# A change to a kernel

A Trainium2 kernel in Tile. Each change is traced through the code before it is run; then its result is given, and at the end why.

## The inputs

From the reference program:

~~~python
kernel_name = 'mk_perceiver_d1_seqx_r2_e246e9'
~~~

The reference program's inputs, by name, type and shape:

~~~text
x: float32 [8, 64, 512]
ctx_1024: float32 [8, 1601, 512]
L0_xattn_Wq: float32 [512, 512]
L0_xattn_bq: float32 [512]
L0_xattn_Wk: float32 [512, 512]
L0_xattn_bk: float32 [512]
L0_xattn_Wv: float32 [512, 512]
L0_xattn_bv: float32 [512]
L0_xattn_Wo: float32 [512, 512]
L0_xattn_bo: float32 [512]
L0_attn_Wk: float32 [512, 64]
L0_attn_Wv: float32 [512, 64]
L0_attn_Wq: float32 [8, 512, 64]
L0_attn_Wp: float32 [512, 512]
L0_attn_bp: float32 [512]
L0_ffn_rW: float32 [512, 8]
L0_ffn_rb: float32 [8]
L0_ffn_W1: float32 [8, 512, 2048]
L0_ffn_b1: float32 [8, 2048]
L0_ffn_W2: float32 [8, 2048, 512]
L0_ffn_b2: float32 [8, 512]
L0_ffn_sW1: float32 [2, 512, 2048]
L0_ffn_sb1: float32 [2, 2048]
L0_ffn_sW2: float32 [2, 2048, 512]
L0_ffn_sb2: float32 [2, 512]
~~~

## The kernel

This version passes the check below.

~~~python
from contextlib import ExitStack
import numpy as np
import concourse.bass as bass
import concourse.tile as tile
from concourse import mybir
from concourse.masks import make_identity
from concourse._compat import with_exitstack
F32 = mybir.dt.float32
U32 = mybir.dt.uint32
AF = mybir.ActivationFunctionType
ALU = mybir.AluOpType
AX = mybir.AxisListType
PSUM = bass.MemoryType.PSUM
P = 128
B, SQ, E = 8, 64, 512
SKV = 1601
NT = B * SQ
NTT = NT // P
NC = E // P
H1, HD1 = 16, 32
NG = H1 // 4
NP1 = H1 // 2
H2, HD2 = 8, 64
NP2 = H2 // 2
NEXP, NSH = 8, 2
HID = 2048
NHC = HID // P
EPS = 1e-5
NEG = -1e30
SEC = 512
CAPS = (256, 192, 160, 144, 128, 128, 128, 128)
OFFS = tuple(sum(CAPS[:k]) for k in range(NEXP))
TOT = sum(CAPS)
NOV = 6
ROWS = -(-(TOT + NOV * P) // P) * P
I32 = mybir.dt.int32
@with_exitstack
def perceiver_kernel(
    ctx: ExitStack,
    tc: tile.TileContext,
    x, ctxT, wqT, wkT, wvT, woT, bq, bk, bv, bo,
    aWk, aWv, aWq, aWp, abp,
    rW, rb, W1, b1, W2, b2, sW1, sb1, sW2, sb2,
    out,
):
    nc = tc.nc
    const = ctx.enter_context(tc.tile_pool(name="const", bufs=1))
    big = ctx.enter_context(tc.tile_pool(name="big", bufs=1))
    lnp = ctx.enter_context(tc.tile_pool(name="lnp", bufs=2))
    ident = const.tile([P, P], F32, name="ident")
    make_identity(nc, ident)
    eps_t = const.tile([P, 1], F32, name="eps_t")
    nc.vector.memset(eps_t, EPS)
    one_t = const.tile([P, 1], F32, name="one_t")
    nc.vector.memset(one_t, 1.0)
    res = big.tile([P, NTT, E], F32, name="res")
    nc.sync.dma_start(out=res, in_=x.rearrange("(tt p) e -> p tt e", p=P))
    def bias_cols(src, n, name):
        t = const.tile([P, n], F32, name=name)
        nc.scalar.dma_start(out=t, in_=src)
        return t
    def bias_row(src, n, name):
        t = const.tile([P, n], F32, name=name)
        nc.scalar.dma_start(out=t, in_=src.partition_broadcast(P))
        return t
    def load_w(pool, src, name):
        t = pool.tile([P, NC, src.shape[1]], F32, name=name)
        nc.scalar.dma_start(out=t, in_=src.rearrange("(c p) f -> p c f", p=P))
        return t
    def layernorm(tt, xn=None):
        st = lnp.tile([P, 6], F32, name="ln_st")
        nc.vector.bn_stats(st, res[:, tt, :])
        mv = lnp.tile([P, 2], F32, name="ln_mv")
        nc.vector.bn_aggr(mv, st)
        rs = lnp.tile([P, 1], F32, name="ln_rs")
        nc.scalar.activation(rs, mv[:, 1:2], AF.Sqrt, bias=eps_t)
        nc.vector.reciprocal(rs, rs)
        if xn is None:
            xn = lnp.tile([P, E], F32, name="ln_xn")
        nc.vector.tensor_scalar(xn, res[:, tt, :], mv[:, 0:1], rs, ALU.subtract, ALU.mult)
        return xn
    def transposed(xnT, tt, xn, pool, tag):
        pt = pool.tile([P, NC, P], F32, tag=tag, name=f"pt_{tag}")
        for c in range(NC):
            nc.tensor.transpose(pt[:, c, :], xn[:, c * P : (c + 1) * P], ident)
        nc.scalar.copy(xnT[:, :, tt * P : (tt + 1) * P], pt)
    with ExitStack() as ph:
        wp = ph.enter_context(tc.tile_pool(name="xw", bufs=1))
        cxp = ph.enter_context(tc.tile_pool(name="cx", bufs=3))
        kvp = ph.enter_context(tc.tile_pool(name="kv", bufs=2))
        atp = ph.enter_context(tc.tile_pool(name="at", bufs=2))
        tmp = ph.enter_context(tc.tile_pool(name="xt", bufs=3))
        accp = ph.enter_context(tc.tile_pool(name="acc", bufs=2))
        ps_kv = ph.enter_context(tc.tile_pool(name="ps_kv", bufs=3, space=PSUM))
        ps_s = ph.enter_context(tc.tile_pool(name="ps_s", bufs=3, space=PSUM))
        ps_o = ph.enter_context(tc.tile_pool(name="ps_o", bufs=1, space=PSUM))
        wk = load_w(wp, wkT, "wk")
        wv = load_w(wp, wvT, "wv")
        bk_t = bias_cols(bk, NC, "bk_t")
        bq_t = bias_cols(bq, NC, "bq_t")
        wq = load_w(wp, wqT, "wq")
        bv_t = bias_cols(bv, NC, "bv_t")
        bo_t = bias_row(bo, E, "bo_t")
        wo = load_w(wp, woT, "wo")
        secs = [(b, s0, min(SEC, SKV - s0)) for b in range(B) for s0 in range(0, SKV, SEC)]
        kv = {}
        attn = {}
        accs = {}
        def chunks(n):
            return [(c, min(P, n - c * P)) for c in range((n + P - 1) // P)]
        def kv_units(i):
            b, s0, n = secs[i]
            cx = cxp.tile([P, NC, SEC], F32, name="cx")
            nc.sync.dma_start(
                out=cx[:, :, :n], in_=ctxT[b, :, s0 : s0 + n].rearrange("(c p) s -> p c s", p=P)
            )
            kT = kvp.tile([P, NG, SEC], F32, name="kT")
            v = kvp.tile([P, SEC // P, NP1, 65], F32, name="v")
            kv[i] = (kT, v)
            def k_unit(g):
                ps = ps_kv.tile([P, SEC], F32, tag="kv", name="ps_k")
                for c in range(NC):
                    nc.tensor.matmul(
                        ps[:, :n], wk[:, c, g * P : (g + 1) * P], cx[:, c, :n],
                        start=c == 0, stop=c == NC - 1,
                    )
                nc.scalar.activation(kT[:, g, :n], ps[:, :n], AF.Identity, bias=bk_t[:, g : g + 1])
            def v_unit(t, w):
                ps = ps_kv.tile([P, E], F32, tag="kv", name="ps_v")
                for c in range(NC):
                    nc.tensor.matmul(
                        ps[:w], cx[:, c, t * P : t * P + w], wv[:, c, :],
                        start=c == 0, stop=c == NC - 1,
                    )
                nc.scalar.copy(v[:w, t, :, 0:64], ps[:w].rearrange("p (h d) -> p h d", d=64))
                nc.gpsimd.memset(v[:w, t, :, 64:65], 1.0)
            units = [lambda g=g: k_unit(g) for g in range(NG)]
            units += [lambda t=t, w=w: v_unit(t, w) for t, w in chunks(n)]
            return units
        qT = wp.tile([P, NG, NT], F32, name="qT")
        qbd = [wp.tile([P, NG, 4 * SQ], F32, name=f"qbd{j}") for j in range(2)]
        for t in qbd:
            nc.gpsimd.memset(t, 0.0)
        def score_units(i):
            b, s0, n = secs[i]
            kT, _ = kv[i]
            q = qbd[b % 2]
            if s0 == 0:
                for j in range(4):
                    nc.gpsimd.tensor_copy(
                        q[32 * j : 32 * j + 32, :, j * SQ : (j + 1) * SQ],
                        qT[32 * j : 32 * j + 32, :, b * SQ : (b + 1) * SQ],
                    )
            at = atp.tile([P, SEC // P, H1 * SQ], F32, name="at")
            attn[i] = at
            def unit(t, w, h):
                ps = ps_s.tile([P, 2, 4 * SQ], F32, tag="s", name="ps_s")
                for g in range(2):
                    nc.tensor.matmul(
                        ps[:w, g, :], kT[:, 2 * h + g, t * P : t * P + w], q[:, 2 * h + g, :],
                        start=True, stop=True,
                    )
                ps2 = ps[:w].rearrange("p g q -> p (g q)")
                neg = tmp.tile([P, 512], F32, name="neg")
                nc.scalar.activation(neg[:w], ps2, AF.Relu, scale=-1.0)
                pos = tmp.tile([P, 512], F32, name="pos")
                nc.scalar.activation(pos[:w], ps2, AF.Relu)
                nc.scalar.activation(neg[:w], neg[:w], AF.Identity, bias=one_t[:w])
                nc.vector.reciprocal(neg[:w], neg[:w])
                nc.gpsimd.tensor_add(at[:w, t, h * 512 : (h + 1) * 512], pos[:w], neg[:w])
            return [lambda t=t, w=w, h=h: unit(t, w, h) for t, w in chunks(n) for h in range(2)]
        tails = []
        def out_units(i):
            b, s0, n = secs[i]
            at, (_, v) = attn.pop(i), kv.pop(i)
            if s0 == 0:
                accs[b] = accp.tile([P, NP1, 65], F32, name="acc_o")
            acc = accs[b]
            cs = chunks(n)
            bank = {}
            def unit(p):
                half = p // 4
                if p % 4 == 0:
                    bank[half] = ps_o.tile([P, 4, 65], F32, tag=f"o{half}", name=f"ps_o{half}")
                ps = bank[half]
                for t, w in cs:
                    nc.tensor.matmul(
                        ps[:, p % 4, :], at[:w, t, p * P : (p + 1) * P], v[:w, t, p, :],
                        start=t == 0, stop=t == cs[-1][0],
                    )
                if p % 4 == 3:
                    dst = acc[:, half * 4 : half * 4 + 4, :]
                    if s0 == 0:
                        nc.vector.tensor_copy(dst, ps)
                    else:
                        nc.vector.tensor_add(dst, ps, dst)
                if p == NP1 - 1 and s0 + n == SKV:
                    tails.append(lambda: finish(b))
            return [lambda p=p: unit(p) for p in range(NP1)]
        ctT = {}
        def finish(b):
            acc = accs.pop(b)
            rec = accp.tile([P, NP1, 1], F32, name="rec")
            nc.vector.reciprocal(rec, acc[:, :, 64:65])
            cn = accp.tile([P, NP1, 64], F32, name="cn")
            nc.vector.tensor_tensor(cn, acc[:, :, 0:64], rec.to_broadcast([P, NP1, 64]), ALU.mult)
            pt = ps_kv.tile([P, NG, P], F32, tag="kv", name="pt_o")
            for g in range(NG):
                nc.tensor.transpose(
                    pt[:, g, :], cn[:, 2 * g : 2 * g + 2, :].rearrange("p a d -> p (a d)"), ident
                )
            if b % 2 == 0:
                ctT[b // 2] = accp.tile([P, NG, P], F32, name="ctT")
            dst = ctT[b // 2]
            for j in range(4):
                r = slice(32 * j, 32 * j + 32)
                c0 = (j % 2) * SQ
                nc.vector.tensor_tensor(
                    dst[r, :, (b % 2) * SQ : (b % 2 + 1) * SQ],
                    pt[r, :, c0 : c0 + SQ],
                    bv_t[r].rearrange("p (g o) -> p g o", o=1).to_broadcast([32, NG, SQ]),
                    ALU.add,
                )
            if b % 2:
                tails.append(lambda: project(b // 2))
        def project(tt):
            c = ctT.pop(tt)
            ps = ps_kv.tile([P, E], F32, tag="kv", name="ps_wo")
            for g in range(NG):
                nc.tensor.matmul(ps, c[:, g, :], wo[:, g, :], start=g == 0, stop=g == NG - 1)
            nc.vector.tensor_add(res[:, tt, :], ps, res[:, tt, :])
        for u in kv_units(0):
            u()
        xnT = big.tile([P, NC, NT], F32, name="xnT")
        for tt in range(NTT):
            transposed(xnT, tt, layernorm(tt), ps_kv, "kv")
            nc.gpsimd.tensor_add(res[:, tt, :], res[:, tt, :], bo_t)
        for g in range(NG):
            ps = ps_kv.tile([P, NT], F32, tag="kv", name="ps_q")
            for c in range(NC):
                nc.tensor.matmul(
                    ps, wq[:, c, g * P : (g + 1) * P], xnT[:, c, :], start=c == 0, stop=c == NC - 1
                )
            nc.vector.tensor_scalar(
                qT[:, g, :], ps, bq_t[:, g : g + 1], float(1.0 / np.sqrt(HD1)), ALU.add, ALU.mult
            )
        for i in range(len(secs) + 2):
            streams = []
            if i + 1 < len(secs):
                streams.append(kv_units(i + 1))
            if i < len(secs):
                streams.append(score_units(i))
            if 0 <= i - 1 < len(secs):
                streams.append(out_units(i - 1))
            ready, tails[:] = list(tails), []
            order = sorted(
                ((k + 0.5) / len(s), n, k) for n, s in enumerate(streams) for k in range(len(s))
            )
            for j, (_, n, k) in enumerate(order):
                streams[n][k]()
                if j == len(order) // 2:
                    for u in ready:
                        u()
                    ready = []
            for u in ready:
                u()
        while tails:
            tails.pop(0)()
    w1p = ctx.enter_context(tc.tile_pool(name="w1", bufs=5))
    w2p = ctx.enter_context(tc.tile_pool(name="w2", bufs=5))
    NQ = 4
    QW = HID // NQ
    def load_quarter(a, bb, e, q):
        w1t = w1p.tile([P, NC, QW], F32, name="w1t")
        nc.sync.dma_start(
            out=w1t,
            in_=a[bass.ds(e, 1), :, q * QW : (q + 1) * QW].rearrange("o (c p) f -> p (o c) f", p=P),
        )
        w2t = w2p.tile([P, QW // P, E], F32, name="w2t")
        nc.sync.dma_start(
            out=w2t,
            in_=bb[bass.ds(e, 1), q * QW : (q + 1) * QW, :].rearrange("o (c p) d -> p (o c) d", p=P),
        )
        return w1t, w2t
    dram = ctx.enter_context(tc.tile_pool(name="slots", bufs=1, space=bass.MemoryType.DRAM))
    xs = dram.tile([ROWS, E], F32, name="xs")
    ys_d = dram.tile([ROWS, E], F32, name="ys_d")
    b1_t = const.tile([P, NSH, NHC], F32, name="b1_t")
    nc.scalar.dma_start(out=b1_t, in_=sb1)
    zero = const.tile([P, E], F32, name="zero")
    nc.gpsimd.memset(zero, 0.0)
    for t in (xs, ys_d):
        nc.gpsimd.dma_start(
            out=t.rearrange("(n p) e -> p n e", p=P),
            in_=zero.rearrange("p (o e) -> p o e", o=1).to_broadcast([P, ROWS // P, E]),
        )
    b2_t = const.tile([NSH + NEXP, E], F32, name="b2_t")
    nc.scalar.dma_start(out=b2_t[0:NSH, :], in_=sb2)
    nc.scalar.dma_start(out=b2_t[NSH:, :], in_=b2)
    rw_t = load_w(const, rW, "rw_t")
    rb_t = bias_row(rb, NEXP, "rb_t")
    with ExitStack() as ph:
        wp = ph.enter_context(tc.tile_pool(name="aw", bufs=1))
        sp = ph.enter_context(tc.tile_pool(name="as", bufs=2))
        ps_a = ph.enter_context(tc.tile_pool(name="ps_a", bufs=4, space=PSUM))
        ps_b = ph.enter_context(tc.tile_pool(name="ps_b", bufs=2, space=PSUM))
        wq = load_w(wp, aWq, "awq")
        wk = load_w(wp, aWk, "awk")
        wv = load_w(wp, aWv, "awv")
        abp_t = bias_row(abp, E, "abp_t")
        wpj = load_w(wp, aWp, "awp")
        ahead = [load_quarter(sW1, sW2, q // NQ, q % NQ) for q in range(5)]
        mask = wp.tile([P, 1, SQ], F32, name="mask")
        nc.gpsimd.memset(mask, 0.0)
        for j in range(2):
            m = mask[j * SQ : (j + 1) * SQ, 0, :]
            nc.gpsimd.affine_select(
                out=m, in_=m, compare_op=ALU.is_ge, fill=NEG, base=0,
                pattern=[[-1, SQ]], channel_multiplier=1,
            )
        xnT = big.tile([P, NC, NT], F32, name="xnT")
        for tt in range(NTT):
            transposed(xnT, tt, layernorm(tt), ps_a, "a")
            nc.gpsimd.tensor_add(res[:, tt, :], res[:, tt, :], abp_t)
        kT = wp.tile([HD2, NT], F32, name="akT")
        ps = ps_a.tile([P, NT], F32, tag="a", name="ps_ak")
        for c in range(NC):
            nc.tensor.matmul(ps[:HD2], wk[:, c, :], xnT[:, c, :], start=c == 0, stop=c == NC - 1)
        nc.vector.tensor_copy(kT, ps[:HD2])
        qh = wp.tile([HD2, B, H2, SQ], F32, name="aqh")
        for f in range(NC):
            ps = ps_a.tile([P, B, SQ], F32, tag="a", name="ps_aq")
            for c in range(NC):
                nc.tensor.matmul(
                    ps.rearrange("p b q -> p (b q)"), wq[:, c, f * P : (f + 1) * P], xnT[:, c, :],
                    start=c == 0, stop=c == NC - 1,
                )
            for j in range(2):
                nc.scalar.mul(
                    qh[:, :, 2 * f + j, :], ps[j * HD2 : (j + 1) * HD2], float(E ** -0.5)
                )
        v = wp.tile([SQ, B, HD2], F32, name="av")
        ps = ps_a.tile([P, B, HD2], F32, tag="a", name="ps_av")
        for b in range(B):
            for c in range(NC):
                nc.tensor.matmul(
                    ps[:SQ, b, :], xnT[:, c, b * SQ : (b + 1) * SQ], wv[:, c, :],
                    start=c == 0, stop=c == NC - 1,
                )
        nc.vector.tensor_copy(v, ps[:SQ])
        oT = wp.tile([P, NP2, NT], F32, name="aoT")
        def scores(tt):
            ps = ps_b.tile([P, 2 * NP2, SQ], F32, tag="b", name="ps_as")
            for bb in range(2):
                b = 2 * tt + bb
                for p in range(NP2):
                    nc.tensor.matmul(
                        ps[:, bb * NP2 + p, :],
                        qh[:, b, 2 * p : 2 * p + 2, :].rearrange("d h q -> d (h q)"),
                        kT[:, b * SQ : (b + 1) * SQ],
                        start=True, stop=True,
                    )
            shape = [P, 2 * NP2, SQ]
            s = sp.tile(shape, F32, name="s")
            nc.vector.tensor_tensor(s, ps, mask.to_broadcast(shape), ALU.add)
            mx = sp.tile([P, 2 * NP2, 1], F32, name="mx")
            nc.vector.tensor_reduce(mx, s, AX.X, ALU.max)
            nc.vector.tensor_tensor(s, s, mx.to_broadcast(shape), ALU.subtract)
            nc.scalar.activation(s, s, AF.Exp)
            sm = sp.tile([P, 2 * NP2, 1], F32, name="sm")
            nc.vector.tensor_reduce(sm, s, AX.X, ALU.add)
            nc.vector.reciprocal(sm, sm)
            nc.vector.tensor_tensor(s, s, sm.to_broadcast(shape), ALU.mult)
            return s
        def values(tt, s):
            for bb in range(2):
                b = 2 * tt + bb
                pt = ps_a.tile([P, NP2, P], F32, tag="a", name="pt_a")
                for p in range(NP2):
                    nc.tensor.transpose(pt[:SQ, p, :], s[:, bb * NP2 + p, :], ident)
                aT = sp.tile([SQ, H2 * SQ], F32, name="aT")
                nc.scalar.copy(aT, pt[:SQ].rearrange("p a r -> p (a r)"))
                po = ps_a.tile([P, NP2, 2, SQ], F32, tag="a", name="po_a")
                nc.tensor.matmul(
                    po[:HD2].rearrange("p a j q -> p (a j q)"), v[:, b, :], aT, start=True, stop=True
                )
                for j in range(2):
                    nc.vector.tensor_copy(
                        oT[j * HD2 : (j + 1) * HD2, :, b * SQ : (b + 1) * SQ], po[:HD2, :, j, :]
                    )
            ps = ps_a.tile([P, E], F32, tag="a", name="ps_ap")
            for p in range(NP2):
                nc.tensor.matmul(
                    ps, oT[:, p, tt * P : (tt + 1) * P], wpj[:, p, :],
                    start=p == 0, stop=p == NP2 - 1,
                )
            nc.vector.tensor_add(res[:, tt, :], ps, res[:, tt, :])
        pending = scores(0)
        for tt in range(NTT):
            nxt = scores(tt + 1) if tt + 1 < NTT else None
            values(tt, pending)
            pending = nxt
    gp = ctx.enter_context(tc.tile_pool(name="gate", bufs=1))
    hp = ctx.enter_context(tc.tile_pool(name="hid", bufs=3))
    xgp = ctx.enter_context(tc.tile_pool(name="xg", bufs=2))
    yp = ctx.enter_context(tc.tile_pool(name="yo", bufs=2))
    b1p = ctx.enter_context(tc.tile_pool(name="b1e", bufs=2))
    gat = ctx.enter_context(tc.tile_pool(name="gat", bufs=4))
    ps_h = ctx.enter_context(tc.tile_pool(name="ps_h", bufs=4, space=PSUM))
    ps_y = ctx.enter_context(tc.tile_pool(name="ps_y", bufs=1, space=PSUM))
    iota = gp.tile([P, NEXP], F32, name="iota")
    nc.gpsimd.iota(
        iota, pattern=[[1, NEXP]], base=0, channel_multiplier=0,
        allow_small_or_imprecise_dtypes=True,
    )
    ones = gp.tile([P, P], F32, name="ones")
    nc.gpsimd.memset(ones, 1.0)
    tri = gp.tile([P, P], F32, name="tri")
    nc.gpsimd.affine_select(
        out=tri, in_=ones, compare_op=ALU.is_gt, fill=0.0, base=0,
        pattern=[[1, P]], channel_multiplier=-1,
    )
    cap_t = gp.tile([P, NEXP], F32, name="cap_t")
    off_t = gp.tile([P, NEXP], F32, name="off_t")
    for k in range(NEXP):
        nc.gpsimd.memset(cap_t[:, k : k + 1], float(CAPS[k]))
        nc.gpsimd.memset(off_t[:, k : k + 1], float(OFFS[k]))
    xnT = big.tile([P, NC, NT], F32, name="xnT")
    xn = big.tile([P, NTT, E], F32, name="xn")
    for tt in range(NTT):
        transposed(xnT, tt, layernorm(tt, xn[:, tt, :]), ps_h, "h")
    NE = NSH + NEXP
    psg = ps_h.tile([P, NTT, NEXP], F32, tag="h", name="ps_g")
    for tt in range(NTT):
        for c in range(NC):
            nc.tensor.matmul(
                psg[:, tt, :], xnT[:, c, tt * P : (tt + 1) * P], rw_t[:, c, :],
                start=c == 0, stop=c == NC - 1,
            )
    gates = gp.tile([P, NTT, NEXP], F32, name="gates")
    nc.vector.tensor_tensor(
        gates, psg, rb_t.rearrange("p (o e) -> p o e", o=1).to_broadcast([P, NTT, NEXP]), ALU.add
    )
    top = gp.tile([P, NTT, 8], F32, name="top")
    idx = gp.tile([P, NTT, 8], U32, name="idx")
    for tt in range(NTT):
        nc.vector.max(top[:, tt, :], gates[:, tt, :])
        nc.vector.max_index(idx[:, tt, :], top[:, tt, :], gates[:, tt, :])
    idxf = gp.tile([P, NTT, 2], F32, name="idxf")
    nc.vector.tensor_copy(idxf, idx[:, :, 0:2])
    picks = gp.tile([P, 3, NTT, NEXP], F32, name="picks")
    iota_b = iota.rearrange("p (o e) -> p o e", o=1).to_broadcast([P, NTT, NEXP])
    for j in range(2):
        nc.vector.tensor_tensor(
            picks[:, j], iota_b, idxf[:, :, j : j + 1].to_broadcast([P, NTT, NEXP]), ALU.is_equal
        )
    nc.vector.tensor_add(picks[:, 2], picks[:, 0], picks[:, 1])
    pr = gp.tile([P, NTT, 2], F32, name="pr")
    wt = gp.tile([P, NTT, NE], F32, name="wt")
    def probabilities():
        nc.vector.tensor_tensor(
            pr, top[:, :, 0:2], top[:, :, 0:1].to_broadcast([P, NTT, 2]), ALU.subtract
        )
        nc.scalar.activation(pr, pr, AF.Exp)
        den = gp.tile([P, NTT, 1], F32, name="den")
        nc.vector.tensor_reduce(den, pr, AX.X, ALU.add)
        nc.vector.reciprocal(den, den)
        nc.vector.tensor_tensor(pr, pr, den.to_broadcast([P, NTT, 2]), ALU.mult)
        nc.vector.memset(wt[:, :, 0:NSH], 1.0 / NSH)
        sel = gp.tile([P, 2, NTT, NEXP], F32, name="sel")
        for j in range(2):
            nc.vector.tensor_tensor(
                sel[:, j], picks[:, j], pr[:, :, j : j + 1].to_broadcast([P, NTT, NEXP]), ALU.mult
            )
        nc.vector.tensor_add(wt[:, :, NSH:], sel[:, 0], sel[:, 1])
    probabilities()
    slot_i = gp.tile([P, 2, NTT], I32, name="slot_i")
    ord_i = gp.tile([P, NEXP], I32, name="ord_i")
    ovx_i = gp.tile([P, NOV + 1], I32, name="ovx_i")
    def row(t, n):
        return t.rearrange("p (o e) -> p o e", o=1).to_broadcast([P, n, NEXP])
    def route():
        both = picks[:, 2].rearrange("p t e -> p (t e)")
        pc = ps_h.tile([P, 2, NTT, NEXP], F32, tag="h", name="ps_c")
        nc.tensor.matmul(pc[:, 0].rearrange("p t e -> p (t e)"), tri, both, start=True, stop=True)
        nc.tensor.matmul(pc[:, 1].rearrange("p t e -> p (t e)"), ones, both, start=True, stop=True)
        before = gp.tile([P, NTT + 1, NEXP], F32, name="before")
        nc.vector.memset(before[:, 0, :], 0.0)
        for tt in range(NTT):
            nc.vector.tensor_add(before[:, tt + 1, :], before[:, tt, :], pc[:, 1, tt, :])
        rank = gp.tile([P, NTT, NEXP], F32, name="rank")
        nc.vector.tensor_add(rank, pc[:, 0], before[:, 0:NTT, :])
        count = before[:, NTT, :]
        key = gp.tile([P, NEXP], F32, name="key")
        nc.vector.scalar_tensor_tensor(key, count, float(NEXP), iota, ALU.mult, ALU.subtract)
        skey = gp.tile([P, 8], F32, name="skey")
        sidx = gp.tile([P, 8], U32, name="sidx")
        nc.vector.max(skey, key)
        nc.vector.max_index(sidx, skey, key)
        nc.vector.tensor_copy(ord_i, sidx)
        ordf = gp.tile([P, NEXP], F32, name="ordf")
        nc.vector.tensor_copy(ordf, sidx)
        shape = [P, NEXP, NEXP]
        place = gp.tile(shape, F32, name="place")
        nc.vector.tensor_tensor(
            place, ordf.rearrange("p (k o) -> p k o", o=1).to_broadcast(shape), row(iota, NEXP),
            ALU.is_equal,
        )
        work = gp.tile(shape, F32, name="work")
        cnt_k = gp.tile([P, NEXP], F32, name="cnt_k")
        nc.vector.tensor_tensor(work, place, row(count, NEXP), ALU.mult)
        nc.vector.tensor_reduce(cnt_k, work, AX.X, ALU.add)
        over = gp.tile([P, NEXP], F32, name="over")
        nc.vector.tensor_tensor(over, cnt_k, cap_t, ALU.subtract)
        nb = gp.tile([P, NEXP], F32, name="nb")
        nc.vector.tensor_single_scalar(nb, over, 0.0, op=ALU.is_gt)
        for m in (P, 2 * P):
            nc.vector.scalar_tensor_tensor(nb, over, float(m), nb, ALU.is_gt, ALU.add)
        upto = gp.tile([P, NEXP + 1], F32, name="upto")
        nc.vector.memset(upto[:, 0:1], 0.0)
        for k in range(NEXP):
            nc.vector.tensor_add(upto[:, k + 1 : k + 2], upto[:, k : k + 1], nb[:, k : k + 1])
        far_k = gp.tile([P, NEXP], F32, name="far_k")
        nc.vector.scalar_tensor_tensor(
            far_k, upto[:, 0:NEXP], float(P), cap_t, ALU.mult, ALU.subtract
        )
        nc.vector.tensor_scalar_add(far_k, far_k, float(TOT))
        by_e = {}
        for name, src in (("cap", cap_t), ("off", off_t), ("far", far_k)):
            nc.vector.tensor_tensor(
                work, place, src.rearrange("p (k o) -> p k o", o=1).to_broadcast(shape), ALU.mult
            )
            by_e[name] = gp.tile([P, NEXP], F32, name=f"{name}_e")
            nc.vector.tensor_reduce(
                by_e[name], work.rearrange("p k e -> p e k"), AX.X, ALU.add
            )
        near = gp.tile([P, NTT, NEXP], F32, name="near")
        nc.vector.tensor_tensor(near, rank, row(by_e["cap"], NTT), ALU.is_lt)
        nc.vector.tensor_sub(by_e["off"], by_e["off"], by_e["far"])
        nc.vector.tensor_tensor(near, near, row(by_e["off"], NTT), ALU.mult)
        nc.vector.tensor_tensor(rank, rank, row(by_e["far"], NTT), ALU.add)
        nc.vector.tensor_add(rank, rank, near)
        slot = gp.tile([P, 2, NTT, NEXP], F32, name="slot")
        for j in range(2):
            nc.vector.tensor_mul(slot[:, j], picks[:, j], rank)
        slot_f = gp.tile([P, 2, NTT], F32, name="slot_f")
        nc.vector.tensor_reduce(slot_f, slot, AX.X, ALU.add)
        nc.vector.tensor_copy(slot_i, slot_f)
        ovx = gp.tile([P, NOV + 1], F32, name="ovx")
        for j in range(NOV):
            nc.vector.tensor_single_scalar(nb, upto[:, 0:NEXP], float(j), op=ALU.is_le)
            nc.vector.scalar_tensor_tensor(
                over, upto[:, 1 : NEXP + 1], float(j), nb, ALU.is_gt, ALU.mult
            )
            nc.vector.tensor_mul(over, over, ordf)
            nc.vector.tensor_reduce(ovx[:, j : j + 1], over, AX.X, ALU.add)
        nc.vector.tensor_copy(ovx[:, NOV : NOV + 1], upto[:, NEXP : NEXP + 1])
        nc.vector.tensor_copy(ovx_i, ovx)
        for tt in range(NTT):
            for j in range(2):
                nc.gpsimd.indirect_dma_start(
                    out=xs[:, :],
                    out_offset=bass.IndirectOffsetOnAxis(ap=slot_i[:, j, tt : tt + 1], axis=0),
                    in_=xn[:, tt, :], in_offset=None,
                )
    def add_biases():
        pw = ps_h.tile([P, NTT, P], F32, tag="h", name="ps_wt")
        for tt in range(NTT):
            nc.tensor.transpose(pw[:NE, tt, :], wt[:, tt, :], ident)
        wT = gp.tile([NE, NTT, P], F32, name="wT")
        nc.vector.tensor_copy(wT, pw[:NE])
        for tt in range(NTT):
            ps = ps_h.tile([P, E], F32, tag="h", name="ps_b2")
            nc.tensor.matmul(ps, wT[:, tt, :], b2_t, start=True, stop=True)
            nc.vector.tensor_add(res[:, tt, :], ps, res[:, tt, :])
    outT = out.rearrange("(tt p) e -> tt p e", p=P)
    banks = [0]
    def bank(shape):
        t = ps_y.tile([P, E], F32, tag=f"y{banks[0] % 4}", name="y")
        banks[0] += 1
        n = int(np.prod(shape[1:]))
        t = t[:, :n]
        return t if len(shape) == 2 else t.rearrange("p (a b) -> p a b", a=shape[1])
    class Shared:
        def __init__(self, e):
            self.e = e
            self.w = {}
        def weights(self, q):
            if q not in self.w:
                k = self.e * NQ + q
                self.w[q] = ahead[k] if k < len(ahead) else load_quarter(sW1, sW2, self.e, q)
            return self.w[q]
        n = NT
        x = xnT
        def start(self):
            pass
        def bias(self, hc):
            return b1_t[:, self.e, hc : hc + 1]
        def second(self, hc, hT):
            if hc == 0:
                self.y = [bank([P, E]) for _ in range(NTT)]
            w2t = self.w[hc // (NHC // NQ)][1]
            for tt in range(NTT):
                nc.tensor.matmul(
                    self.y[tt], hT[:, tt * P : (tt + 1) * P], w2t[:, hc % (NHC // NQ), :],
                    start=hc == 0, stop=hc == NHC - 1,
                )
                if hc == NHC - 1:
                    nc.vector.scalar_tensor_tensor(
                        res[:, tt, :], self.y[tt], 1.0 / NSH, res[:, tt, :], ALU.mult, ALU.add
                    )
                    if self.e == NSH - 1:
                        nc.sync.dma_start(out=outT[tt], in_=res[:, tt, :])
    class Routed:
        def __init__(self, e, r0, n):
            self.e, self.r0, self.n = e, r0, n
            self.w = {}
            self.parts = [(s, min(P, n - s)) for s in range(0, n, P)]
            self.whole = n % P == 0
            self.b1e = None
        def weights(self, q):
            if self.b1e is None:
                if callable(self.e):
                    self.e = self.e()
                self.b1e = b1p.tile([P, 1, NHC], F32, name="b1e")
                nc.sync.dma_start(out=self.b1e, in_=b1[:, bass.ds(self.e, 1), :])
            if q not in self.w:
                self.w[q] = load_quarter(W1, W2, self.e, q)
            return self.w[q]
        def rows(self, t, s, w):
            return t[self.r0 + s : self.r0 + s + w, :] if isinstance(self.r0, int) else \
                t[bass.ds(self.r0 + s, w), :]
        def start(self):
            self.x = xgp.tile([P, NC, CAPS[0]], F32, name="xgT")
            for s, w in self.parts:
                xg = xgp.tile([P, E], F32, name="xg")
                nc.scalar.dma_start(out=xg[:w], in_=self.rows(xs, s, w))
                pt = ps_h.tile([P, NC, P], F32, tag="h", name="pt_x")
                for c in range(NC):
                    nc.tensor.transpose(pt[:, c, :w], xg[:w, c * P : (c + 1) * P], ident[:w, :w])
                nc.vector.tensor_copy(self.x[:, :, s : s + w], pt[:, :, :w])
            self.x = self.x[:, :, : self.n]
        def bias(self, hc):
            return self.b1e[:, 0, hc : hc + 1]
        def second(self, hc, hT):
            first, last = hc == 0, hc == NHC - 1
            w2t = self.w[hc // (NHC // NQ)][1][:, hc % (NHC // NQ), :]
            if self.whole:
                if first:
                    self.y = [bank([P, E]) for _ in self.parts]
                for y, (s, w) in zip(self.y, self.parts):
                    nc.tensor.matmul(y, hT[:, s : s + w], w2t, start=first, stop=last)
                if last:
                    for y, (s, w) in zip(self.y, self.parts):
                        yo = yp.tile([P, E], F32, name="yo")
                        nc.vector.tensor_copy(yo, y)
                        nc.scalar.dma_start(out=self.rows(ys_d, s, w), in_=yo)
                return
            if first:
                self.y = [bank([P, 2, self.n]) for _ in range(2)]
            for d in range(NC):
                nc.tensor.matmul(
                    self.y[d // 2][:, d % 2, :], w2t[:, d * P : (d + 1) * P], hT[:, : self.n],
                    start=first and d % 2 == 0, stop=last, skip_group_check=True,
                )
            if last:
                self.yT = yp.tile([P, NC, CAPS[1]], F32, name="yT")
                for h in range(2):
                    nc.vector.tensor_copy(self.yT[:, 2 * h : 2 * h + 2, : self.n], self.y[h])
                later.append(self.turn)
        def turn(self):
            for s, w in self.parts:
                pt = ps_h.tile([P, NC, P], F32, tag="h", name="pt_y")
                for d in range(NC):
                    nc.tensor.transpose(pt[:w, d, :], self.yT[:, d, s : s + w], ident)
                yo = yp.tile([P, E], F32, name="yo")
                nc.vector.tensor_copy(yo[:w], pt[:w].rearrange("p c d -> p (c d)"))
                nc.scalar.dma_start(out=self.rows(ys_d, s, w), in_=yo[:w])
    later = []
    def run(blocks, at=None):
        pending = None
        for n, blk in enumerate(blocks):
            for hc in range(NHC):
                w1t = blk.weights(hc // (NHC // NQ))[0]
                if hc == 0 and n == 0:
                    blk.start()
                f = (hc % (NHC // NQ)) * P
                ph = ps_h.tile([P, NT], F32, tag="h", name="ps_h")
                for c in range(NC):
                    nc.tensor.matmul(
                        ph[:, : blk.n], w1t[:, c, f : f + P], blk.x[:, c, :],
                        start=c == 0, stop=c == NC - 1,
                    )
                hT = hp.tile([P, NT], F32, name="hT")
                nc.scalar.activation(hT[:, : blk.n], ph[:, : blk.n], AF.Gelu, bias=blk.bias(hc))
                if pending is not None:
                    pending[0].second(*pending[1:])
                pending = (blk, hc, hT)
                if at and (n, hc) in at:
                    at[n, hc]()
                if hc == 3:
                    while later:
                        later.pop(0)()
                if hc == NHC - 3 and n + 1 < len(blocks):
                    blocks[n + 1].start()
        pending[0].second(*pending[1:])
        while later:
            later.pop(0)()
    def expert_in(t, k):
        return lambda: nc.values_load(
            t[0:1, k : k + 1], engines=[mybir.EngineType.SP], min_val=0, max_val=NEXP - 1,
            skip_runtime_bounds_check_because="an index that max_index gave among eight",
        )
    def combine():
        for tt in range(NTT):
            for j in range(2):
                g = gat.tile([P, E], F32, name="g")
                nc.gpsimd.indirect_dma_start(
                    out=g, out_offset=None, in_=ys_d[:, :],
                    in_offset=bass.IndirectOffsetOnAxis(ap=slot_i[:, j, tt : tt + 1], axis=0),
                )
                nc.vector.scalar_tensor_tensor(
                    res[:, tt, :], g, pr[:, tt, j : j + 1], res[:, tt, :], ALU.mult, ALU.add
                )
    run(
        [Shared(0)] + [Routed(expert_in(ord_i, k), OFFS[k], CAPS[k]) for k in range(NEXP)],
        at={(0, 3): route, (0, NHC // 2): add_biases},
    )
    n_over = nc.values_load(
        ovx_i[0:1, NOV : NOV + 1], min_val=0, max_val=NOV,
        skip_runtime_bounds_check_because="no routing of 512 tokens needs more blocks",
    )
    for j in range(NOV):
        with tc.If(n_over > j):
            run([Routed(expert_in(ovx_i, j), TOT + j * P, P)])
    run([Shared(1)], at={(0, 1): combine})
def kernel(**inputs):
    import concourse.bacc as bacc
    from concourse.bass_utils import run_bass_kernel_spmd
    a = {k: np.asarray(v) for k, v in inputs.items()}
    def cols(v):
        w = v.reshape(v.shape[:-1] + (-1, P))
        return np.moveaxis(w, -1, 0)
    arrays = {
        "x": a["x"].reshape(NT, E),
        "ctxT": a["ctx_1024"].transpose(0, 2, 1),
        "wqT": a["L0_xattn_Wq"].T,
        "wkT": a["L0_xattn_Wk"].T,
        "wvT": a["L0_xattn_Wv"].T,
        "woT": a["L0_xattn_Wo"].T,
        "bq": cols(a["L0_xattn_bq"]),
        "bk": cols(a["L0_xattn_bk"]),
        "bv": cols(a["L0_xattn_bv"]),
        "bo": a["L0_xattn_bo"],
        "aWk": a["L0_attn_Wk"],
        "aWv": a["L0_attn_Wv"],
        "aWq": a["L0_attn_Wq"].transpose(1, 0, 2).reshape(E, H2 * HD2),
        "aWp": a["L0_attn_Wp"],
        "abp": a["L0_attn_bp"],
        "rW": a["L0_ffn_rW"],
        "rb": a["L0_ffn_rb"],
        "W1": a["L0_ffn_W1"],
        "b1": cols(a["L0_ffn_b1"]),
        "W2": a["L0_ffn_W2"],
        "b2": a["L0_ffn_b2"],
        "sW1": a["L0_ffn_sW1"],
        "sb1": cols(a["L0_ffn_sb1"]),
        "sW2": a["L0_ffn_sW2"],
        "sb2": a["L0_ffn_sb2"],
    }
    nc = bacc.Bacc("TRN2", target_bir_lowering=False, num_devices=1)
    feed, args = {}, []
    for name, v in arrays.items():
        v = np.ascontiguousarray(v)
        feed[f"in_{name}_dram"] = v
        args.append(
            nc.dram_tensor(
                f"in_{name}_dram", v.shape, mybir.dt.from_np(v.dtype), kind="ExternalInput"
            ).ap()
        )
    args.append(nc.dram_tensor("out_dram", (NT, E), F32, kind="ExternalOutput").ap())
    with tile.TileContext(nc) as tc:
        perceiver_kernel(tc, *args)
    r = run_bass_kernel_spmd(nc, [feed], core_ids=[0])
    return r.results[0]["out_dram"].reshape(B, SQ, E)
~~~

## The check

Each version is built for the chip and then run in the instruction-level simulator with its race detector on. The run must end, and the outputs must be finite and agree with the reference within bounds. A version can fail by a data race, a semaphore race, a deadlock, NaN or inf, wrong values, a read of memory that it has not written, or a refusal by the build. The simulator fills memory that was never written with NaN and refuses most reads of bytes that still belong to an earlier tile. Tile gives a tile its slot at its first write; tiles of one tag take their slots in the order in which the code first writes them, while other ready work may be reordered; a deadlock over slots is found when the kernel is built.

## Change 1, to the kernel above

~~~diff
--- before.py
+++ after.py
@@ -730,9 +730,11 @@
         ovx_i[0:1, NOV : NOV + 1], min_val=0, max_val=NOV,
         skip_runtime_bounds_check_because="no routing of 512 tokens needs more blocks",
     )
-    for j in range(NOV):
-        with tc.If(n_over > j):
-            run([Routed(expert_in(ovx_i, j), TOT + j * P, P)])
+    with tc.If(n_over > 0):
+        run([Routed(expert_in(ovx_i, 0), TOT, P)])
+        for j in range(1, NOV):
+            with tc.If(n_over > j):
+                run([Routed(expert_in(ovx_i, j), TOT + j * P, P)])
     run([Shared(1)], at={(0, 1): combine})
 def kernel(**inputs):
     import concourse.bacc as bacc
~~~

### Trace

1. The single hunk. The flat loop `for j in range(NOV): with tc.If(n_over > j)` becomes an outer `tc.If(n_over > 0)` holding block 0, with blocks 1..5 as inner `tc.If(n_over > j)`. It touches the register value `n_over`, `ovx_i`, rows of `xs` and `ys_d`, the pools `w1p`, `w2p` (5 bufs), `b1p`, `xgp`, `yp` (2), `hp` (3), `ps_h` (tag "h", 4 banks), `ps_y` (tags y0..y3) and the counter `banks`. No engine instruction, shape or pool is added.

2. Do the same blocks run? Block j ran when `n_over > j`. Now block j ≥ 1 runs when `n_over > 0` and `n_over > j`, and the second condition implies the first.
- n_over = 0: none, both versions.
- n_over = 1: block 0.
- n_over = 3: blocks 0, 1, 2.
- n_over = 6: all six.
The sets are equal at every value.

3. Are the row indices the same? TOT = 256+192+160+144+4·128 = 1264. Block 0 gets `TOT`, equal to `TOT + 0 * P`. Block 1 starts at 1392, block 3 at 1648, and block 5 covers 1904..2031. ROWS = ceil(2032/128)·128 = 2048, so the last block is in bounds. `r0` stays a Python int, so `rows` takes the static slice. Both DRAM tiles are zero-filled over `ROWS // P` blocks by `for t in (xs, ys_d)`, so unused slots hold zeros before any read.

4. Is the expert index right? `expert_in(ovx_i, 0)` reads `t[0:1, 0:1]`, which `nc.vector.tensor_copy(ovx_i, ovx)` writes in `route`, during the first `run`. The lambda binds `t` and `k` as arguments of `expert_in`, so the loop variable is not captured late. It is called in `weights` on first use, inside the `If` of its own block, and its value is used only by that block's `b1e` and `load_quarter` DMAs on SP.

5. Is `n_over` defined for the inner branches? It is loaded before the outer `If`, with no `engines=` restriction, and no printed line rewrites it. The load therefore precedes all six comparisons on every path. Its lifetime spans the same six bodies as before. Block 0's expert value has its last use at quarter 3 (hc = 12), before the first inner `If`, so no extra value stays live across the inner branches.

6. Does Python-side state leak across scopes? `run` ends with `pending[0].second(*pending[1:])` and drains `later`. With n = 128, `whole` is true and `turn` is never queued. The trace order of bodies is 0..5 as before, so `banks` counts identically. The first `run` takes 4 (Shared) + 2 (256) + 2+2+2 (192, 160, 144) + 4·1 = 16. Block 0 gets y0, block 1 y1, block 3 y3, block 4 y0, block 5 y1, and `Shared(1)` starts at 22, tag y2.

7. Can the slots deadlock, now that block 0's tiles belong to the scope that encloses the inner blocks? Block 0 takes 4 `w1t` and 4 `w2t` of 5 slots, one `b1e`, `xgT`, `xg`, `yo` of 2, and y0, the only slot of its tag, which block 4 needs again. Every accessor of these tiles is traced in block 0's `run`, ahead of the first inner `If`. The last read of y0 is `nc.vector.tensor_copy(yo, y)`, and the last read of `yo` is the DMA to `ys_d`. A release depends only on the tile's accessors, and none of them waits on an inner block, so no cycle can be formed from the printed lines. The scheduler's code for nested scopes is not printed.

8. Is a race possible between block 0's tail and block 1? Block 0's store covers `ys_d` rows 1264..1391 and block 1's covers 1392..1519, so they are disjoint. SBUF and PSUM slot reuse goes through tile releases, and an `If` body is scheduled as a unit not interleaved with outside instructions. Block 4's `start=first` matmul on y0 follows the release of block 0's tile. The kernel holds no hand-written semaphore, and no block with waits was removed.

9. Do the later readers see the stores? `combine` gathers from `ys_d[:, :]`, whole-tile, so it depends on every traced write, including those two levels deep. `run([Shared(1)]...)` stays outside the outer `If`, at the original indentation. Its weights use k = 4 from `ahead` (written before any `If`) and k = 5..7 from fresh loads, as before.

10. Is nesting legal? Tile offers `For_i_w_nested_ifs`, a cascade of nested ifs, so an `If` inside an `If` is a supported form. The depth here is two. The Trainium skill does not say anything about a depth limit for conditional nesting.

11. Forecast. The conditions, rows, bank tags and expert indices match at every value of `n_over`, and no certain fault turned up. What remains is the builder's handling of the nested scope: a refusal ranks first, a slot deadlock second. The riskiest new access is block 4's reuse of y0 from the enclosing scope, closed by `nc.vector.tensor_copy(yo, y)` ending block 0's use before any inner `If`. The version is expected to pass.

Verdict before the run: it passes the check (chance of passing: 88 in 100).

### Result

The version deadlocked.

~~~text
DeadlockException: Deadlock detected!
Tile w1t_7524 (needed by I-7518, BassTileConditionalBlock from kernel.py::733) is waiting for a slot of tag 'w1t' (without tag= or offset=, a tile's tag is its name) of pool 'w1' (bufs=5); only 1 of that tag's slots is held (by w1t_5150), but this control-flow block can't start until as many are free as its body uses.
If the tiles on a line above must be live at the same time, raise bufs= for their tag or give some of them another tag.
  line 784, in kernel: with tile.TileContext(nc) as tc:
~~~

## Trying a fix

The message says that the block from line 733, the outer `with tc.If(n_over > 0):`, needs slots of `w1t` and that one of five is held, by w1t_5150. The holder is likely the fifth pair of `ahead = [... for q in range(5)]`: k = 4 belongs to `Shared(1)`, read only after the conditional, while k = 0..3 end with `Shared(0)`. A flat body loaded 4 quarters, so 4 + 1 = 5 fitted. The nested body contains 6 × 4 = 24 loads and so likely counts all five slots. The holder waits for code behind the block, and the block waits for the holder. A repair must hold none across the block. Raising `bufs` to 6 could let the body claim six. `w2t` has the same slip; `range(4)` mends both.

~~~diff
--- before.py
+++ after.py
@@ -310,5 +310,5 @@
         abp_t = bias_row(abp, E, "abp_t")
         wpj = load_w(wp, aWp, "awp")
-        ahead = [load_quarter(sW1, sW2, q // NQ, q % NQ) for q in range(5)]
+        ahead = [load_quarter(sW1, sW2, q // NQ, q % NQ) for q in range(4)]
         mask = wp.tile([P, 1, SQ], F32, name="mask")
         nc.gpsimd.memset(mask, 0.0)
~~~

With four pairs ahead, every `w1t` and `w2t` written before the outer `If` has its last reader before it, so all five slots come free. `Shared(1)` then finds `k < len(ahead)` false at k = 4 and loads that quarter itself, with the same expert and columns. No space is added. The remaining risk is the count for a nested body in another tag, such as `ps_h` or `y0`, but no tile of those is held across the block. Chance of passing: 85 in 100.

The patched version passed the check.

The run confirms that freeing the fifth `w1t` and `w2t` slot cures the fault for the check, with the nesting kept; the patched version was not run on a chip. That the nested body asks for all five `w1t` slots follows from the two runs: four free slots were too few and five were enough. The builder's code for the count is not printed, and `w2t` was not tested alone. "A repair must hold none across the block" is too strong: the passing kernel's four-tile bodies fitted beside a held slot. Given up is the early load of `Shared(1)`'s first quarter.

## Why change 1 failed

The message gives the rule: a conditional block starts only when as many slots of a tag are free as its body uses. A tile written before the block and read after it therefore lowers what the body may ask for.

In the passing kernel each `tc.If` body held one `Routed` block with `NQ = 4` weight quarters, exactly what one held slot left, so the same prefetch was safe. The readers of the held tile, the `Shared(1)` matmuls, write tag "h" tiles that come after the block's own in code order, so they cannot run first to free it.

On a chip. The build stops while the instructions are being ordered, so no program exists and nothing reaches a chip.

The trace in hindsight. Step 7 counted correctly that "Block 0 takes 4 `w1t` and 4 `w2t` of 5 slots", but went wrong in concluding that "no cycle can be formed from the printed lines". It followed only the releases of block 0's tiles. It did not ask whether the fifth slot was free, and it treated the outer block as able to start on block 0's needs alone.

Step 9 had the missing fact, "k = 4 from `ahead` (written before any `If`)", but used it only to show that the data were written, not that the tile stays live across the whole conditional region.

Step 11 named the reuse of y0 as the riskiest access and ranked a refusal above a slot deadlock. The patched version leaves the nesting and the reuse of y0 as they were and passes, so neither is a fault by itself. The row and bank counts of steps 3 and 6 hold on recount.

To carry over. When a change widens the body of a `tc.If`, for example by nesting other blocks in it, take each pool tag, subtract from `bufs` the tiles written before the block and read after it, and, for each tag where such a tile holds a slot, compare what is left with the tiles of the whole body, inner blocks included. A tag with no slot held across the block is not at risk in this way: the patched outer body has 24 `w1t` tiles for 5 slots and passes.
